# Group normalisation, 1x1-convolution self-attention over head pairs, output projection, residual add

A Trainium2 kernel in raw Bass, and a series of changes to it. Each change is traced through the code, then its result is given.

The kernel runs one body per head pair, with loops over batches and pairs and separate plans for the `start`, `loop`, `last`, `first` and `final` bodies. Each body has 16 steps. In a step the tensor engine forms scores in `ps_s` and accumulates values in `ps_o`, the scalar engine takes exponentials, the vector engine splits the low parts and normalises, and GpSimd adds the denominators and the residual. Smaller tiles (`qk`, `v`, `t`, `max`, `turn`, `den`, `avg`, `out`) share four PSUM side banks; `side_plan` lists them and `assign_banks` places them, so that every engine counts `side_ready` and `side_free` from the same tables. Operands are split into a high and a low float32r part, and the row maximum enters the scores through row `D` of `qb`. Semaphores alone order the engines, and the sync engine streams weights and input behind them.

## The inputs

The reference program's inputs, by name, type and shape:

~~~text
x: float32 [8, 768, 32, 32]
L0_conv_in_proj_w: float32 [2304, 768]
L0_conv_in_proj_b: float32 [2304]
L0_conv_out_proj_w: float32 [768, 768]
L0_conv_out_proj_b: float32 [768]
~~~

## The kernel

This version passes the check below.

~~~python
from contextlib import ExitStack
import concourse.bass as bass
from concourse import mybir
F32 = mybir.dt.float32
F32R = mybir.dt.float32r
ALU = mybir.AluOpType
ACT = mybir.ActivationFunctionType
AX_X = mybir.AxisListType.X
P = 128
HALF = 512
D = 64
GROUPS = 32
GN_EPS = 1e-5
SIDES = 4
V_BANK, TURN_BANKS = 1, (2, 3)
SCALE = 0.125
def side_plan(kind, CT):
    def whole(name, *indices):
        return [(name, i, 0, CT) for i in indices]
    def slots(name, i, first, end):
        return [(name, i, first, end)]
    def mix(a, b):
        return [x for k in range(max(len(a), len(b))) for x in a[k:k + 1] + b[k:k + 1]]
    def out(*indices):
        return [] if kind == "start" else whole("out", *indices)
    last, later, more = kind == "last", kind != "start", kind != "final"
    plan = [
        whole("t", 0) + slots("qk", 0, 0, 3),
        slots("qk", 0, 3, CT) + later * whole("den", 1) + last * whole("avg", 0),
        last * whole("avg", 1) + slots("qk", 1, 0, 3) + whole("max", 0),
        slots("qk", 1, 3, CT) + whole("max", 2),
        whole("max", 4, 6) + whole("t", 1) + whole("max", 1, 3),
        mix(out(0, 1, 2, 3), whole("max", 5, 7, 8, 9)),
        mix(out(4, 5, 6, 7), whole("max", 10, 11, 12, 13)),
        whole("max", 14) + out(8) + whole("max", 15) + out(9) + whole("turn", 0, 1) + out(10, 11),
        more * slots("qk", 0, 0, 4),
        more * slots("qk", 0, 4, CT) + whole("den", 0),
    ]
    if more:
        v = [[("v", i, j, j + 1) for j in range(CT)] for i in range(2)]
        plan += [
            slots("qk", 1, 0, 4) + whole("max", 0),
            slots("qk", 1, 4, CT) + whole("max", 2) + v[0][0:1] + whole("max", 4),
            mix(whole("max", 6, 1, 3, 5), v[0][1:4]),
            mix(whole("max", 7, 8, 9, 10), v[0][4:] + v[1][0:1]),
            mix(whole("max", 11, 12, 13, 14), v[1][1:3]),
            whole("max", 15) + v[1][3:5] + whole("turn", 0, 1) + v[1][5:],
        ]
    return plan + [[]] * (16 - len(plan))
def assign_banks(plan, CT):
    reading = {"qk": 3, "v": 1, "t": 1}
    banks, writing, free, at = {}, [False] * SIDES, [0] * SIDES, 0
    for g, step in enumerate(plan):
        for name, i, first, end in step:
            key = (name, i, g // 8 if name in ("qk", "max", "turn") else 0)
            if first == 0:
                bank = min((free[k], k) for k in range(SIDES) if not writing[k])[1]
                banks[key], writing[bank] = bank, True
            if end == CT:
                writing[banks[key]] = False
            if name != "avg":
                at += 1
                free[banks[key]] = at + reading.get(name, 0)
    if ("v", 1, 0) in banks:
        part = max(key[2] for key in banks)
        number = {banks["turn", k, part]: TURN_BANKS[k] for k in range(2)}
        number.setdefault(banks["v", 1, 0], V_BANK)
        others = set(range(SIDES)) - set(number.values())
        number.update(zip(sorted(set(range(SIDES)) - set(number)), sorted(others)))
        banks = {key: number[bank] for key, bank in banks.items()}
    return banks
def ended(step, CT):
    return [(name, i) for name, i, _, end in step if end == CT]
def conv_attention_kernel(nc, x, w_all, b_qkv, b_out, group_mean, out):
    B, C, S = x.shape
    CT = C // P
    PAIRS = C // P
    KT = S // P
    NH = S // HALF
    STEPS = 2 * KT
    LAG = 2
    UNIT = CT * P
    OUTS = CT * NH
    Y_RING = 4
    MAXES = KT * NH
    assert S == NH * HALF and NH == 2 and D * 2 == P
    w_hi_dram = nc.dram_tensor("w_hi_scratch", [PAIRS * 4, P, UNIT], F32, kind="Internal").ap()
    w_lo_dram = nc.dram_tensor("w_lo_scratch", [PAIRS * 4, P, UNIT], F32, kind="Internal").ap()
    x_dram = x.rearrange("b (p j) s -> b p j s", j=CT)
    out_dram = out.rearrange("b (p j) s -> b p j s", j=CT)
    PROLOGUE = [[("avg", k) for k in range(2)], [("qk", i) for i in range(2)], [("v", i) for i in range(2)],
                [("max", i) for i in range(MAXES)], [("turn", i) for i in range(2)]]
    PLANS = {kind: side_plan(kind, CT) for kind in ("start", "loop", "last", "first", "final")}
    PLANS["prologue"] = [[(name, i, 0, CT) for tiles in PROLOGUE for name, i in tiles]]
    BANKS = {kind: assign_banks(plan, CT) for kind, plan in PLANS.items()}
    USES = {kind: [list(banks.values()).count(bank) for bank in range(SIDES)] for kind, banks in BANKS.items()}
    OUT_ORDER = [i for step in PLANS["loop"] for name, i in ended(step, CT) if name == "out"]
    BANKS["epilogue"] = {("den", 1, 0): 0, **{("out", i, 0): (k + 1) % SIDES for k, i in enumerate(OUT_ORDER)}}
    class Sides:
        def __init__(self, kind, base):
            self.kind, self.base, self.at = kind, base, [0] * SIDES
        def next(self, name, i, part=0):
            bank = BANKS[self.kind][name, i, part if name in ("qk", "max", "turn") else 0]
            self.at[bank] += 1
            return bank, self.base[bank] + (self.at[bank] - 1)
    def sides_of(n, b, kind):
        if kind == "prologue":
            return Sides(kind, [0] * SIDES)
        if kind == "start":
            return Sides(kind, USES["prologue"])
        more = [USES["last"][k] - USES["loop"][k] for k in range(SIDES)]
        base = [USES["prologue"][k] + USES["start"][k] + (n - 1) * USES["loop"][k] + b * more[k] for k in range(SIDES)]
        if kind == "epilogue":
            base = [base[k] - USES["loop"][k] + USES["final"][k] for k in range(SIDES)]
        return Sides(kind, base)
    with ExitStack() as ctx:
        def sb(name, shape, dt=F32):
            return ctx.enter_context(nc.sbuf_tensor(name, shape, dt))
        def sem(name):
            return ctx.enter_context(nc.semaphore(name))
        y = sb("y", [P, CT, S])
        xs = sb("xs", [P, 2, S])
        xh = sb("xh", [P, CT, S], F32R)
        xl = sb("xl", [P, CT, S], F32R)
        wqk = [sb(f"wqk_{x}", [P, CT, P], F32R) for x in ("h", "l")]
        wv = [sb(f"wv_{x}", [P, CT, P], F32R) for x in ("h", "l")]
        wo = [sb(f"wo_{x}", [P, CT, P], F32R) for x in ("h", "l")]
        qa = sb("qa", [P, 2, S], F32R)
        ka = sb("ka", [P, 2, S], F32R)
        qb = sb("qb", [P, 2, S], F32R)
        kb = sb("kb", [P, 2, S], F32R)
        v_t = sb("v_t", [P, S])
        v = sb("v", [P, KT, 2, P], F32R)
        p_f = sb("p_f", [P, 2, S])
        p_h = sb("p_h", [P, 2, S], F32R)
        p_l = sb("p_l", [P, 2, S], F32R)
        sums = sb("sums", [P, 2, S])
        o_bot = sb("o_bot", [P, HALF])
        o_sum = sb("o_sum", [P, HALF])
        o_rcp = sb("o_rcp", [P, HALF])
        o_n = sb("o_n", [P, S])
        oh = sb("oh", [P, S], F32R)
        ol = sb("ol", [P, S], F32R)
        y_part = sb("y_part", [P, Y_RING, HALF])
        mx = sb("mx", [P, NH, KT])
        mx_row = sb("mx_row", [P, KT])
        ident = sb("ident", [P, P])
        ones = sb("ones", [P, D])
        bqk = sb("bqk", [P, 2])
        bv = sb("bv", [P, 1])
        bout = sb("bout", [P, CT])
        gmean = sb("gmean", [P, P])
        st = sb("st", [P, CT * NH, 6])
        mv = sb("mv", [P, 2])
        g_mean = sb("g_mean", [P, 1])
        g_diff = sb("g_diff", [P, 1])
        g_sq = sb("g_sq", [P, 1])
        g_var = sb("g_var", [P, 1])
        g_rstd = sb("g_rstd", [P, 1])
        minus_half = sb("minus_half", [P, 1])
        ps_s = ctx.enter_context(nc.psum_tensor("ps_s", [P, S], F32))
        ps_o = ctx.enter_context(nc.psum_tensor("ps_o", [P, S], F32))
        side = [ctx.enter_context(nc.psum_tensor(f"side{k}", [P, HALF], F32)) for k in range(SIDES)]
        consts_in = sem("consts_in")
        w_raw_in = [sem(f"w_raw_in{i}") for i in range(2)]
        w_split_out = [sem(f"w_split_out{i}") for i in range(2)]
        wqk_in = sem("wqk_in")
        wv_in = sem("wv_in")
        wo_in = sem("wo_in")
        y_in = sem("y_in")
        y_stored = sem("y_stored")
        xs_in = [sem(f"xs_in{i}") for i in range(2)]
        consts_set = sem("consts_set")
        w_hi_done = sem("w_hi_done")
        w_lo_done = sem("w_lo_done")
        side_ready = [sem(f"side_ready{k}") for k in range(SIDES)]
        side_free = [sem(f"side_free{k}") for k in range(SIDES)]
        stats_done = sem("stats_done")
        gn_step = sem("gn_step")
        gn_rstd = sem("gn_rstd")
        x_cent = sem("x_cent")
        x_hi = sem("x_hi")
        x_lo = sem("x_lo")
        qk_hi = sem("qk_hi")
        v_hi = sem("v_hi")
        max_done = sem("max_done")
        scores = sem("scores")
        p_done = sem("p_done")
        p_hi = sem("p_hi")
        p_lo = sem("p_lo")
        p_sum = sem("p_sum")
        pv = sem("pv")
        bot = sem("bot")
        o_added = sem("o_added")
        o_norm = sem("o_norm")
        o_hi = sem("o_hi")
        o_lo = sem("o_lo")
        y_added = sem("y_added")
        block = ctx.enter_context(nc.Block())
        def wait(eng, s, value):
            if not isinstance(value, int) or value > 0:
                eng.wait_ge(s, value)
        def loop(eng, body):
            body(0, 0, 0, "start")
            with eng.Fori(0, B - 1) as b:
                with eng.Fori(1, PAIRS - 1) as pr:
                    body(b * PAIRS + pr, pr, b, "loop")
                body(b * PAIRS + PAIRS - 1, PAIRS - 1, b, "last")
                body((b + 1) * PAIRS, 0, b + 1, "first")
            with eng.Fori(1, PAIRS - 1) as pr:
                body((B - 1) * PAIRS + pr, pr, B - 1, "loop")
            body(B * PAIRS - 1, PAIRS - 1, B - 1, "final")
        def next_pair(pair):
            return (pair + 1) % PAIRS if isinstance(pair, int) else pair + 1
        @block.sync
        def _(sp):
            def load_slot(b, j, ring, waits=()):
                src = x_dram[b, :, j, :]
                if not isinstance(b, int):
                    sp.lower_val(src.offset * 4)
                for _, value in waits:
                    if not isinstance(value, int):
                        sp.lower_val(value)
                for s, value in waits:
                    sp.wait_ge(s, value)
                sp.dma_start(xs[:, ring, :], src).then_inc(xs_in[ring], 16)
            def load_unit(tiles, done, pair, which, waits=(), bias=None):
                u = pair * 4 + which
                pairs = [(t[:].bitcast(F32), d[u].rearrange("p (j n) -> p j n", j=CT))
                         for t, d in zip(tiles, (w_hi_dram, w_lo_dram))]
                if bias is not None:
                    pairs.append((bias, b_qkv[pair * 3 + which]))
                if not isinstance(u, int):
                    for _, src in pairs:
                        sp.lower_val(src.offset * 4)
                for _, value in waits:
                    if not isinstance(value, int):
                        sp.lower_val(value)
                for s, value in waits:
                    sp.wait_ge(s, value)
                for dst, src in pairs:
                    sp.dma_start(dst, src).then_inc(done, 16)
            sp.dma_start(bout[:], b_out).then_inc(consts_in, 16)
            sp.dma_start(gmean[:], group_mean).then_inc(consts_in, 16)
            third = CT // 2
            raw = [y[:, third * i:third * (i + 1), :].rearrange("p j s -> p (j s)") for i in range(2)]
            split = [[t[:, third * i:third * (i + 1), :].rearrange("p j s -> p (j s)").bitcast(F32).rearrange(
                "p (u n) -> p u n", u=4) for i in range(2)] for t in (xh, xl)]
            for i in range(PAIRS + 1):
                if i < PAIRS:
                    if i >= 2:
                        sp.wait_ge(w_lo_done, i - 1)
                    sp.dma_start(raw[i % 2], w_all[i]).then_inc(w_raw_in[i % 2], 16)
                    if i >= 2:
                        sp.wait_ge(stats_done, i - 1)
                    load_slot(0, i, i % 2)
                if i >= 1:
                    k = i - 1
                    sp.wait_ge(w_lo_done, i)
                    for d, t in ((w_hi_dram, split[0]), (w_lo_dram, split[1])):
                        sp.dma_start(d[4 * k:4 * k + 4].rearrange("u p n -> p u n"), t[k % 2]).then_inc(w_split_out[k % 2], 16)
            for i in range(2):
                sp.wait_ge(w_split_out[i], 32 * (PAIRS // 2))
            load_unit(wqk, wqk_in, 0, 0, bias=bqk[:, 0:1])
            load_unit(wv, wv_in, 0, 2, bias=bv[:])
            load_unit(wo, wo_in, 0, 3)
            for j in range(CT):
                load_slot(0, j, j % 2, [(stats_done, CT) if j < 2 else (x_lo, j - 1)])
            sp.dma_start(y[:], x_dram[0]).then_inc(y_in, 16)
            load_unit(wqk, wqk_in, 0, 1, [(qk_hi, 3)], bqk[:, 1:2])
            def body(n, pair, b, kind):
                q = next_pair(pair)
                nxt = kind != "final"
                stats = kind in ("loop", "last") and not (isinstance(b, int) and b == B - 1)
                if stats:
                    if kind == "loop":
                        load_slot(b + 1, pair - 1, 0, [(x_lo, (b + 1) * CT), (stats_done, b * CT + pair + CT - 1)])
                    else:
                        load_slot(b + 1, CT - 2, 0, [(stats_done, (b + 1) * CT + CT - 2)])
                        load_slot(b + 1, CT - 1, 1)
                if nxt:
                    load_unit(wv, wv_in, q, 2, [(v_hi, 2 * n + 1)], bv[:])
                if kind == "last":
                    for j in range(2):
                        load_slot(b + 1, j, j, [(stats_done, (b + 2) * CT)])
                if nxt:
                    load_unit(wqk, wqk_in, q, 0, [(qk_hi, 8 * n + 7)], bqk[:, 0:1])
                if kind == "last":
                    for j in range(2, CT):
                        load_slot(b + 1, j, j % 2, [(x_lo, (b + 1) * CT + j - 1)])
                if kind == "first":
                    dst = out_dram[b - 1]
                    sp.lower_val(dst.offset * 4)
                    sp.wait_ge(y_added, n * OUTS)
                    sp.dma_start(dst, y[:]).then_inc(y_stored, 16)
                if kind != "start":
                    load_unit(wo, wo_in, pair, 3, [(y_added, n * OUTS)])
                if nxt:
                    load_unit(wqk, wqk_in, q, 1, [(qk_hi, 8 * n + 11)], bqk[:, 1:2])
                if kind == "first":
                    src = x_dram[b]
                    sp.lower_val(src.offset * 4)
                    sp.wait_ge(y_stored, b * 16)
                    sp.dma_start(y[:], src).then_inc(y_in, 16)
            loop(sp, body)
            sp.wait_ge(y_added, B * PAIRS * OUTS)
            sp.dma_start(out_dram[B - 1], y[:]).then_inc(y_stored, 16)
            sp.wait_ge(y_stored, 16 * B)
        @block.gpsimd
        def _(pool):
            nc.gpsimd.memset(ident[:], 0.0).then_inc(consts_set, 1)
            pool.wait_ge(consts_set, 1)
            nc.gpsimd.affine_select(out=ident[:], in_=ident[:], compare_op=ALU.not_equal, fill=1.0, base=0,
                                    pattern=[[-1, P]], channel_multiplier=1).then_inc(consts_set, 1)
            pool.wait_ge(consts_set, 2)
            nc.gpsimd.memset(ones[:], 1.0).then_inc(consts_set, 1)
            pool.wait_ge(consts_set, 3)
            nc.gpsimd.memset(minus_half[:], -0.5).then_inc(consts_set, 1)
            pool.wait_ge(consts_set, 4)
            nc.gpsimd.memset(kb[D:D + 1, :, :].bitcast(F32), 1.0).then_inc(consts_set, 1)
            pool.wait_ge(consts_set, 5)
            def read_side(sides, name, i, part, n, b):
                bank, used = sides.next(name, i, part)
                if name == "avg" and i == 1:
                    pool.wait_ge(side_free[bank], used + 1)
                    nc.gpsimd.tensor_tensor(g_rstd[:], g_var[:], minus_half[:], ALU.pow).then_inc(gn_rstd, 1)
                elif name == "out":
                    if i == OUT_ORDER[0]:
                        pool.wait_ge(y_in, 16 * (b + 1))
                    pool.wait_ge(side_free[bank], used + 1)
                    j, half = i // NH, slice((i % NH) * HALF, (i % NH + 1) * HALF)
                    nc.gpsimd.tensor_tensor(y[:, j, half], y[:, j, half], y_part[:, OUT_ORDER.index(i) % Y_RING, :],
                                            ALU.add).then_inc(y_added, 1)
            sides = sides_of(0, 0, "prologue")
            for tiles in PROLOGUE:
                for name, i in tiles:
                    read_side(sides, name, i, 0, 0, 0)
            def body(n, pair, b, kind):
                sides = sides_of(n, b, kind)
                for g, step in enumerate(PLANS[kind]):
                    h, t = g // KT, g % KT
                    if t >= 1:
                        pool.wait_ge(p_done, n * STEPS + g + 1)
                        if t == 1:
                            wait(pool, o_norm, 2 * n - 1 + h)
                        else:
                            pool.wait_ge(p_sum, (n * 2 + h) * (KT - 1) + t - 1)
                        first = p_f[:, (g - 1) % 2, :] if t == 1 else sums[:, h, :]
                        nc.gpsimd.tensor_tensor(sums[:, h, :], first, p_f[:, g % 2, :], ALU.add).then_inc(p_sum, 1)
                    for name, i in ended(step, CT):
                        read_side(sides, name, i, h, n - 1, b - 1 if kind == "first" else b)
            loop(pool, body)
            sides = sides_of(B * PAIRS, B - 1, "epilogue")
            sides.next("den", 1)
            for i in OUT_ORDER:
                read_side(sides, "out", i, 0, B * PAIRS - 1, B - 1)
        @block.scalar
        def _(act):
            act.wait_ge(consts_in, 32)
            third = CT // 2
            for i in range(PAIRS):
                act.wait_ge(w_raw_in[i % 2], 16 * (i // 2 + 1))
                if i >= 2:
                    act.wait_ge(w_split_out[i % 2], 32 * (i // 2))
                part = slice(third * (i % 2), third * (i % 2 + 1))
                nc.scalar.activation(xh[:, part, :], y[:, part, :], ACT.Copy).then_inc(w_hi_done, 1)
            for i in range(2):
                act.wait_ge(w_split_out[i], 32 * (PAIRS // 2))
            def normalise_hi(b, j):
                act.wait_ge(x_cent, b * CT + j + 1)
                nc.scalar.activation(xh[:, j, :], xs[:, j % 2, :], ACT.Copy).then_inc(x_hi, 1)
            def read_side(sides, name, i, part, n, h, last_part):
                bank, used = sides.next(name, i, part)
                ps, half = side[bank], slice(i * HALF, (i + 1) * HALF)
                if name == "qk":
                    act.wait_ge(side_ready[bank], used + 1)
                    bias = bqk[:, h:h + 1]
                    for rows, first, second in ((slice(0, D), qa[0:D], qa[D:P]), (slice(D, P), ka[0:D], kb[0:D])):
                        nc.scalar.activation(first[:, h, half], ps[rows, :], ACT.Identity, bias=bias[rows])
                        nc.scalar.activation(second[:, h, half], ps[rows, :], ACT.Identity, bias=bias[rows]).then_inc(qk_hi, 1)
                elif name == "v":
                    act.wait_ge(side_ready[bank], used + 1)
                    nc.scalar.activation(v_t[:, half], ps[:], ACT.Identity, bias=bv[:]).then_inc(side_free[bank], 1)
                elif name == "t":
                    act.wait_ge(side_ready[bank], used + 1)
                    nc.scalar.activation(v[:, 4 * i:4 * i + 4, :, 0:D], ps[:].rearrange("p (t h d) -> p t h d", t=4, h=2),
                                         ACT.Copy).then_inc(v_hi, 1)
                elif name == "turn":
                    act.wait_ge(side_ready[bank], used + 1)
                    nc.scalar.activation(qb[D:D + 1, h, half], ps[0:1, :], ACT.Copy, scale=-1.0).then_inc(side_free[bank], 1)
                elif name == "out":
                    order = OUT_ORDER.index(i)
                    if order >= Y_RING:
                        act.wait_ge(y_added, n * OUTS + order + 1 - Y_RING)
                    act.wait_ge(side_ready[bank], used + 1)
                    bias = bout[:, i // NH:i // NH + 1] if last_part else 0.0
                    nc.scalar.activation(y_part[:, order % Y_RING, :], ps[:], ACT.Identity, bias=bias).then_inc(side_free[bank], 1)
            def move_bottom(n, h):
                act.wait_ge(pv, n * STEPS + h * KT + KT)
                for i in range(NH):
                    last = nc.scalar.activation(o_bot[D * i:D * i + D, :], ps_o[D:P, i * HALF:(i + 1) * HALF], ACT.Copy)
                last.then_inc(bot, 1)
            def out_high(n):
                act.wait_ge(o_norm, 2 * n + 2)
                nc.scalar.activation(oh[:], o_n[:], ACT.Copy).then_inc(o_hi, 1)
            sides = sides_of(0, 0, "prologue")
            for tiles in PROLOGUE:
                for name, i in tiles:
                    read_side(sides, name, i, 0, 0, 0, False)
                if tiles[0][0] == "avg":
                    for j in range(CT):
                        normalise_hi(0, j)
            def body(n, pair, b, kind):
                sides = sides_of(n, b, kind)
                def read_step(g, step):
                    for name, i in ended(step, CT):
                        ahead = name == "v" or g >= KT
                        read_side(sides, name, i, g // KT, n - 1 if name == "out" else n, 0 if ahead else 1, kind == "first")
                for g, step in enumerate(PLANS[kind]):
                    act.wait_ge(scores, n * STEPS + g + 1)
                    wait(act, p_lo, n * STEPS + g - 1)
                    wait(act, p_sum, n * 2 * (KT - 1) + ((g - 2) // KT) * (KT - 1) + max((g - 2) % KT, 1))
                    nc.scalar.activation(p_f[:, g % 2, :], ps_s[:], ACT.Exp, scale=SCALE).then_inc(p_done, 1)
                    if g == 1 and kind != "start":
                        move_bottom(n - 1, 1)
                    if g == KT + 1:
                        move_bottom(n, 0)
                    wait(act, pv, n * STEPS + g - 1)
                    nc.scalar.activation(p_h[:, g % 2, :], ps_s[:], ACT.Exp, scale=SCALE).then_inc(p_hi, 1)
                    if g == 3 and kind != "start":
                        out_high(n - 1)
                    if kind == "last" and 3 <= g < 3 + CT:
                        normalise_hi(b + 1, g - 3)
                    read_step(g, step)
            loop(act, body)
            n = B * PAIRS
            sides = sides_of(n, B - 1, "epilogue")
            sides.next("den", 1)
            move_bottom(n - 1, 1)
            out_high(n - 1)
            for i in OUT_ORDER:
                read_side(sides, "out", i, 0, n - 1, 1, True)
        @block.vector
        def _(dve):
            def slot_statistics(b, j, ring, loads):
                dve.wait_ge(xs_in[ring], loads * 16)
                for i in range(NH):
                    c = j * NH + i
                    dst = st[:, c, :] if isinstance(c, int) else st[:, bass.ds(c, 1), :]
                    last = nc.vector.bn_stats(dst, xs[:, ring, i * HALF:(i + 1) * HALF])
                last.then_inc(stats_done, 1)
            def centre(b, j):
                if j == 0:
                    dve.wait_ge(gn_rstd, b + 1)
                if isinstance(b, int):
                    before = CT // 2
                else:
                    before = CT + (b - 1) * 8 + CT - 1 if j % 2 == 0 else CT + (b - 1) * 4 + 1
                dve.wait_ge(xs_in[j % 2], (before + j // 2 + 1) * 16)
                x_slot = xs[:, j % 2, :]
                nc.vector.tensor_scalar(x_slot, x_slot, g_mean[:], g_rstd[:], ALU.subtract, ALU.mult).then_inc(x_cent, 1)
            def normalise_lo(b, j):
                dve.wait_ge(x_hi, b * CT + j + 1)
                nc.vector.tensor_tensor(xl[:, j, :], xs[:, j % 2, :], xh[:, j, :].bitcast(F32), ALU.subtract).then_inc(x_lo, 1)
            def read_side(sides, name, i, part, n, h, b):
                bank, used = sides.next(name, i, part)
                ps, half = side[bank], slice(i * HALF, (i + 1) * HALF)
                if name == "qk":
                    tile = (2 * n + h) * NH + i
                    bias = bqk[:, h:h + 1]
                    dve.wait_ge(qk_hi, 2 * tile + 1)
                    nc.vector.scalar_tensor_tensor(qb[0:D, h, half], ps[0:D, :], bias[0:D], qa[0:D, h, half].bitcast(F32),
                                                   ALU.add, ALU.subtract)
                    dve.wait_ge(qk_hi, 2 * tile + 2)
                    nc.vector.scalar_tensor_tensor(ka[D:P, h, half], ps[D:P, :], bias[D:P], ka[0:D, h, half].bitcast(F32),
                                                   ALU.add, ALU.subtract).then_inc(side_free[bank], 1)
                elif name == "t":
                    dve.wait_ge(v_hi, n * NH + i + 1)
                    nc.vector.tensor_tensor(v[:, 4 * i:4 * i + 4, :, D:P], ps[:].rearrange("p (t h d) -> p t h d", t=4, h=2),
                                            v[:, 4 * i:4 * i + 4, :, 0:D].bitcast(F32), ALU.subtract).then_inc(side_free[bank], 1)
                elif name == "max":
                    dve.wait_ge(side_ready[bank], used + 1)
                    nc.vector.tensor_reduce(mx[:, i % NH, i // NH:i // NH + 1], ps[:], AX_X, ALU.max).then_inc(side_free[bank], 1)
                    if i == MAXES - 1:
                        dve.wait_ge(side_free[bank], used + 1)
                        nc.vector.tensor_tensor(mx_row[:], mx[:, 0, :], mx[:, 1, :], ALU.max).then_inc(max_done, 1)
                elif name == "den":
                    dve.wait_ge(side_ready[bank], used + 1)
                    nc.vector.reciprocal(o_rcp[:, 0:HALF // 2], ps[:, 0:HALF // 2])
                elif name == "avg":
                    dve.wait_ge(side_ready[bank], used + 1)
                    if i == 0:
                        nc.vector.tensor_copy(g_mean[:], ps[:, 0:1]).then_inc(side_free[bank], 1)
                        dve.wait_ge(side_free[bank], used + 1)
                        nc.vector.tensor_tensor(g_diff[:], mv[:, 0:1], g_mean[:], ALU.subtract).then_inc(gn_step, 1)
                        dve.wait_ge(gn_step, b * 3 + 2)
                        nc.vector.scalar_tensor_tensor(g_sq[:], g_diff[:], g_diff[:], mv[:, 1:2],
                                                       ALU.mult, ALU.add).then_inc(gn_step, 1)
                    else:
                        nc.vector.tensor_scalar(g_var[:], ps[:, 0:1], GN_EPS, None, ALU.add).then_inc(side_free[bank], 1)
                return bank, used + 1
            def probability_low(n, g):
                dve.wait_ge(p_hi, n * STEPS + g + 1)
                wait(dve, pv, n * STEPS + g - 1)
                nc.vector.tensor_tensor(p_l[:, g % 2, :], p_f[:, g % 2, :], p_h[:, g % 2, :].bitcast(F32),
                                        ALU.subtract).then_inc(p_lo, 1)
            def add_bottom(n, h):
                dve.wait_ge(bot, n * 2 + h + 1)
                for i in range(NH):
                    last = nc.vector.tensor_tensor(o_sum[D * i:D * i + D, :], ps_o[0:D, i * HALF:(i + 1) * HALF],
                                                   o_bot[D * i:D * i + D, :], ALU.add)
                last.then_inc(o_added, 1)
            def invert_rest(den):
                bank, _ = den
                nc.vector.reciprocal(o_rcp[:, HALF // 2:], side[bank][:, HALF // 2:]).then_inc(side_free[bank], 1)
            def normalise_out(n, h, inverted):
                dve.wait_ge(side_free[inverted[0]], inverted[1])
                dve.wait_ge(o_added, n * 2 + h + 1)
                for i in range(NH):
                    last = nc.vector.tensor_tensor(o_n[D * h:D * h + D, i * HALF:(i + 1) * HALF], o_sum[D * i:D * i + D, :],
                                                   o_rcp[D * i:D * i + D, :], ALU.mult)
                last.then_inc(o_norm, 1)
            def out_low(n):
                dve.wait_ge(o_hi, n + 1)
                nc.vector.tensor_tensor(ol[:], o_n[:], oh[:].bitcast(F32), ALU.subtract).then_inc(o_lo, 1)
            third = CT // 2
            for i in range(PAIRS):
                part = slice(third * (i % 2), third * (i % 2 + 1))
                dve.wait_ge(w_hi_done, i + 1)
                if i >= 2:
                    dve.wait_ge(w_split_out[i % 2], 32 * (i // 2))
                nc.vector.tensor_tensor(xl[:, part, :], y[:, part, :], xh[:, part, :].bitcast(F32),
                                        ALU.subtract).then_inc(w_lo_done, 1)
                slot_statistics(0, i, i % 2, i // 2 + 1)
            for i in range(2):
                dve.wait_ge(w_split_out[i], 32 * (PAIRS // 2))
            dve.wait_ge(stats_done, CT)
            nc.vector.bn_aggr(mv[:], st[:]).then_inc(gn_step, 1)
            sides = sides_of(0, 0, "prologue")
            for tiles in PROLOGUE:
                for name, i in tiles:
                    read_side(sides, name, i, 0, 0, 0, 0)
                if tiles[0][0] == "avg":
                    for j in range(CT):
                        centre(0, j)
                        normalise_lo(0, j)
            def body(n, pair, b, kind):
                sides = sides_of(n, b, kind)
                state = {}
                def read_step(g, step):
                    for name, i in ended(step, CT):
                        if g < KT:
                            free = read_side(sides, name, i, 0, n, 1, b + 1)
                        else:
                            free = read_side(sides, name, i, 1, n + 1, 0, b + 1)
                        if name == "den":
                            state["den"] = free
                stats = kind in ("loop", "last") and not (isinstance(b, int) and b == B - 1)
                for g, step in enumerate(PLANS[kind]):
                    if kind == "last" and g == 1:
                        dve.wait_ge(stats_done, (b + 2) * CT)
                    if g >= 1:
                        probability_low(n, g - 1)
                    elif kind != "start":
                        probability_low(n - 1, STEPS - 1)
                    if g == 2 and kind != "start":
                        invert_rest(state["den"])
                        normalise_out(n - 1, 1, state["den"])
                    if g == KT + 2:
                        invert_rest(state["den"])
                        normalise_out(n, 0, state["den"])
                    if g == 1 and kind != "start":
                        add_bottom(n - 1, 1)
                    if g == KT + 1:
                        add_bottom(n, 0)
                    if kind == "last" and g == 1:
                        nc.vector.bn_aggr(mv[:], st[:]).then_inc(gn_step, 1)
                    if kind == "last" and 3 <= g < 3 + CT:
                        centre(b + 1, g - 3)
                    read_step(g, step)
                    if g == 4 and kind != "start":
                        out_low(n - 1)
                    if kind == "last" and 3 <= g < 3 + CT:
                        normalise_lo(b + 1, g - 3)
                    if stats and kind == "loop" and g == KT:
                        slot_statistics(b + 1, pair - 1, 0, CT + b * 8 + pair)
                    if stats and kind == "last" and g == 0:
                        slot_statistics(b + 1, CT - 2, 0, CT + b * 8 + CT - 1)
                        slot_statistics(b + 1, CT - 1, 1, CT + b * 4 + 1)
            loop(dve, body)
            n = B * PAIRS
            sides = sides_of(n, B - 1, "epilogue")
            probability_low(n - 1, STEPS - 1)
            add_bottom(n - 1, 1)
            den = read_side(sides, "den", 1, 0, n, 1, 0)
            invert_rest(den)
            normalise_out(n - 1, 1, den)
            out_low(n - 1)
        @block.tensor
        def _(pe):
            pe.wait_ge(consts_set, 5)
            pe.wait_ge(consts_in, 32)
            ready, newest = {}, {}
            def write_side(sides, piece, part, n, h, b, fresh_x):
                name, i, first, end = piece
                if first == 0:
                    bank, used = sides.next(name, i, part)
                    wait(pe, side_free[bank], used)
                    ready[name, i] = bank, used + 1
                    newest[bank] = name, i
                bank = ready[name, i][0]
                ps, half = side[bank], slice(i * HALF, (i + 1) * HALF)
                if name in ("qk", "v"):
                    w = wqk if name == "qk" else wv
                    if first == 0 and i == 0:
                        if name == "qk":
                            pe.wait_ge(wqk_in, 48 * (2 * n + h + 1))
                        else:
                            pe.wait_ge(wv_in, 48 * (n + 1))
                    for j in range(first, end):
                        if fresh_x and name == "qk" and i == 0:
                            pe.wait_ge(x_lo, b * CT + j + 1)
                        for k, (ww, xx) in enumerate(((w[0], xh), (w[0], xl), (w[1], xh))):
                            last = nc.tensor.matmul(ps[:], ww[:, j, :], xx[:, j, half], start=(j == 0 and k == 0),
                                                    stop=(j == CT - 1 and k == 2))
                elif name == "t":
                    for t in range(4):
                        last = nc.tensor.transpose(ps[:, t * P:(t + 1) * P], v_t[:, (4 * i + t) * P:(4 * i + t + 1) * P], ident[:])
                elif name == "max":
                    wait_ready(("qk", max(i // NH // 4, i % NH)))
                    t, keys = i // NH, slice((i % NH) * HALF, (i % NH + 1) * HALF)
                    last = nc.tensor.matmul(ps[:], qa[:, h, t * P:(t + 1) * P], ka[:, h, keys], start=True, stop=True)
                elif name == "turn":
                    if i == 0:
                        pe.wait_ge(max_done, 2 * n + h + 1)
                    for t in range(4):
                        last = nc.tensor.transpose(ps[0:1, t * P:(t + 1) * P], mx_row[:, 4 * i + t:4 * i + t + 1], ident[:])
                elif name == "den":
                    pe.wait_ge(p_sum, (n * 2 + h + 1) * (KT - 1))
                    for k in range(NH):
                        last = nc.tensor.matmul(ps[D * k:D * k + D, :], ones[:], sums[:, h, k * HALF:(k + 1) * HALF],
                                                start=True, stop=True)
                elif name == "avg":
                    pe.wait_ge(gn_step, b * 3 + 1 + 2 * i)
                    last = nc.tensor.matmul(ps[:, 0:1], gmean[:], mv[:, 0:1] if i == 0 else g_sq[:], start=True, stop=True)
                elif name == "out":
                    if i == OUT_ORDER[0]:
                        pe.wait_ge(wo_in, 32 * (n + 1))
                        pe.wait_ge(o_lo, n + 1)
                    j, cols = i // NH, slice((i % NH) * HALF, (i % NH + 1) * HALF)
                    for k, (ww, oo) in enumerate(((wo[0], oh), (wo[0], ol), (wo[1], oh))):
                        last = nc.tensor.matmul(ps[:], ww[:, j, :], oo[:, cols], start=(k == 0), stop=(k == 2))
                if end == CT:
                    last.then_inc(side_ready[bank], 1)
            def wait_ready(*tiles):
                for tile in tiles:
                    bank, count = ready[tile]
                    if newest[bank] == tile:
                        pe.wait_ge(side_free[bank], count)
            def score_step(n, g):
                h, t = g // KT, g % KT
                wait(pe, p_hi, n * STEPS + g)
                keys = slice(t * P, (t + 1) * P)
                for kk, qq, rows in ((ka, qa, P), (kb, qb, D + 1)):
                    for i in range(NH):
                        last = nc.tensor.matmul(ps_s[:, i * HALF:(i + 1) * HALF], kk[0:rows, h, keys],
                                                qq[0:rows, h, i * HALF:(i + 1) * HALF],
                                                start=(rows == P), stop=(rows != P))
                last.then_inc(scores, 1)
            def value_step(n, g):
                h, t = g // KT, g % KT
                if g in (0, KT // 2):
                    wait_ready(("t", t // 4))
                if t == 0:
                    wait(pe, o_added, n * 2 + h)
                pe.wait_ge(p_hi, n * STEPS + g + 1)
                for k, pp in enumerate((p_h, p_l)):
                    if k == 1:
                        pe.wait_ge(p_lo, n * STEPS + g + 1)
                    for i in range(NH):
                        last = nc.tensor.matmul(ps_o[:, i * HALF:(i + 1) * HALF], v[:, t, h, :],
                                                pp[:, g % 2, i * HALF:(i + 1) * HALF],
                                                start=(t == 0 and k == 0), stop=(t == KT - 1 and k == 1))
                last.then_inc(pv, 1)
            sides = sides_of(0, 0, "prologue")
            for tiles in PROLOGUE:
                for name, i in tiles:
                    write_side(sides, (name, i, 0, CT), 0, 0, 0, 0, True)
            def body(n, pair, b, kind):
                sides = sides_of(n, b, kind)
                def write_step(g, step):
                    k = g // KT
                    for piece in step:
                        name = piece[0]
                        if name == "avg":
                            write_side(sides, piece, k, n, 0, b + 1, False)
                        elif name == "den":
                            write_side(sides, piece, k, n - piece[1], piece[1], b, False)
                        elif name == "out":
                            write_side(sides, piece, k, n - 1, 0, b, False)
                        elif k == 0:
                            write_side(sides, piece, k, n, 1, b, False)
                        else:
                            write_side(sides, piece, k, n + 1, 0, b + 1, kind == "last")
                for g, step in enumerate(PLANS[kind]):
                    if g == 0:
                        for bank in TURN_BANKS:
                            pe.wait_ge(side_free[bank], sides.base[bank])
                    if g == KT:
                        wait_ready(("turn", 0), ("turn", 1))
                    score_step(n, g)
                    if g >= LAG:
                        value_step(n, g - LAG)
                    elif kind != "start":
                        value_step(n - 1, STEPS + g - LAG)
                    if g == 0:
                        pe.wait_ge(side_free[V_BANK], sides.base[V_BANK])
                    write_step(g, step)
            loop(pe, body)
            n = B * PAIRS
            sides = sides_of(n, B - 1, "epilogue")
            for g in range(STEPS - LAG, STEPS):
                value_step(n - 1, g)
            write_side(sides, ("den", 1, 0, CT), 0, n - 1, 1, B - 1, False)
            for i in OUT_ORDER:
                write_side(sides, ("out", i, 0, CT), 0, n - 1, 0, B - 1, False)
def kernel(x, L0_conv_in_proj_w, L0_conv_in_proj_b, L0_conv_out_proj_w, L0_conv_out_proj_b):
    import numpy as np
    import concourse.bacc as bacc
    from concourse.bass_utils import run_bass_kernel_spmd
    x = np.asarray(x)
    B, C, H, W = x.shape
    S, CT, PAIRS = H * W, C // P, C // P
    w_in = np.asarray(L0_conv_in_proj_w).reshape(3, PAIRS, 2, D, P, CT)
    w_qk = w_in[0:2].transpose(1, 4, 2, 5, 0, 3)
    w_qk = w_qk.reshape(PAIRS, P, 2 * CT * P)
    w_v = w_in[2].transpose(0, 3, 4, 1, 2).reshape(PAIRS, P, CT * P)
    w_out = np.asarray(L0_conv_out_proj_w).reshape(P, CT, PAIRS, P)
    w_out = w_out.transpose(2, 3, 1, 0).reshape(PAIRS, P, CT * P)
    b_in = np.asarray(L0_conv_in_proj_b).reshape(3, PAIRS, 2, D)
    b_qk = b_in[0:2].transpose(1, 2, 0, 3).reshape(PAIRS, 2, P)
    b_v = b_in[2].reshape(PAIRS, 1, P)
    arrays = {
        "x_dram": np.ascontiguousarray(x.reshape(B, C, S)),
        "w_all_dram": np.ascontiguousarray(np.concatenate([w_qk, w_v, w_out], axis=2)),
        "b_qkv_dram": np.ascontiguousarray(np.concatenate([b_qk, b_v], axis=1).reshape(PAIRS * 3, P, 1)),
        "b_out_dram": np.ascontiguousarray(np.asarray(L0_conv_out_proj_b).reshape(P, CT)),
        "group_mean_dram": np.kron(np.eye(GROUPS), np.full((P // GROUPS, P // GROUPS), GROUPS / P)).astype(np.float32),
    }
    nc = bacc.Bacc("TRN2", target_bir_lowering=False, num_devices=1)
    args = [nc.dram_tensor(n, a.shape, mybir.dt.from_np(a.dtype), kind="ExternalInput").ap() for n, a in arrays.items()]
    out = nc.dram_tensor("out_dram", (B, C, S), F32, kind="ExternalOutput").ap()
    conv_attention_kernel(nc, *args, out)
    r = run_bass_kernel_spmd(nc, [arrays], core_ids=[0])
    return r.results[0]["out_dram"].reshape(B, C, H, W)
~~~

## The check

Each version is built for the chip and then run in the instruction-level simulator with its race detector on. The run must end, and the outputs must be finite and agree with the reference within bounds. A version can fail by a data race (a PSUM bank conflict among them), a semaphore race, a deadlock, NaN or inf, wrong values, a read of memory that it has not written, or a refusal by the build. The simulator fills memory that was never written with NaN and refuses most reads of bytes that still belong to an earlier tile.

## Change 1, to the kernel above

~~~diff
--- before.py
+++ after.py
@@ -30,11 +30,11 @@
         last * whole("avg", 1) + slots("qk", 1, 0, 3) + whole("max", 0),
         slots("qk", 1, 3, CT) + whole("max", 2),
         whole("max", 4, 6) + whole("t", 1) + whole("max", 1, 3),
-        mix(out(0, 1, 2, 3), whole("max", 5, 7, 8, 9)),
-        mix(out(4, 5, 6, 7), whole("max", 10, 11, 12, 13)),
-        whole("max", 14) + out(8) + whole("max", 15) + out(9) + whole("turn", 0, 1) + out(10, 11),
-        more * slots("qk", 0, 0, 4),
-        more * slots("qk", 0, 4, CT) + whole("den", 0),
+        mix(whole("max", 5, 7, 8, 9), out(0, 1, 2)),
+        mix(whole("max", 10, 11, 12, 13), out(3, 4, 5)),
+        whole("max", 14, 15) + out(6, 7) + whole("turn", 0, 1) + out(8),
+        mix(more * slots("qk", 0, 0, 3), out(9, 10, 11)),
+        more * slots("qk", 0, 3, CT) + whole("den", 0),
     ]
     if more:
         v = [[("v", i, j, j + 1) for j in range(CT)] for i in range(2)]
@@ -319,11 +319,14 @@
             pool.wait_ge(consts_set, 4)
             nc.gpsimd.memset(kb[D:D + 1, :, :].bitcast(F32), 1.0).then_inc(consts_set, 1)
             pool.wait_ge(consts_set, 5)
+            inverted = []
             def read_side(sides, name, i, part, n, b):
                 bank, used = sides.next(name, i, part)
                 if name == "avg" and i == 1:
                     pool.wait_ge(side_free[bank], used + 1)
                     nc.gpsimd.tensor_tensor(g_rstd[:], g_var[:], minus_half[:], ALU.pow).then_inc(gn_rstd, 1)
+                elif name == "den":
+                    inverted.append((bank, used + 1))
                 elif name == "out":
                     if i == OUT_ORDER[0]:
                         pool.wait_ge(y_in, 16 * (b + 1))
@@ -331,6 +334,16 @@
                     j, half = i // NH, slice((i % NH) * HALF, (i % NH + 1) * HALF)
                     nc.gpsimd.tensor_tensor(y[:, j, half], y[:, j, half], y_part[:, OUT_ORDER.index(i) % Y_RING, :],
                                             ALU.add).then_inc(y_added, 1)
+            def normalise_out(n, h, inverted):
+                pool.wait_ge(side_free[inverted[0]], inverted[1])
+                pool.wait_ge(o_added, n * 2 + h + 1)
+                for i in range(NH):
+                    last = nc.gpsimd.tensor_tensor(o_n[D * h:D * h + D, i * HALF:(i + 1) * HALF], o_sum[D * i:D * i + D, :],
+                                                   o_rcp[D * i:D * i + D, :], ALU.mult)
+                last.then_inc(o_norm, 1)
+            def out_low(n):
+                pool.wait_ge(o_hi, n + 1)
+                nc.gpsimd.tensor_tensor(ol[:], o_n[:], oh[:].bitcast(F32), ALU.subtract).then_inc(o_lo, 1)
             sides = sides_of(0, 0, "prologue")
             for tiles in PROLOGUE:
                 for name, i in tiles:
@@ -347,11 +360,19 @@
                             pool.wait_ge(p_sum, (n * 2 + h) * (KT - 1) + t - 1)
                         first = p_f[:, (g - 1) % 2, :] if t == 1 else sums[:, h, :]
                         nc.gpsimd.tensor_tensor(sums[:, h, :], first, p_f[:, g % 2, :], ALU.add).then_inc(p_sum, 1)
+                    if g == 2 and kind != "start":
+                        normalise_out(n - 1, 1, inverted[-1])
+                    if g == 3 and kind != "start":
+                        out_low(n - 1)
+                    if g == KT + 2:
+                        normalise_out(n, 0, inverted[-1])
                     for name, i in ended(step, CT):
                         read_side(sides, name, i, h, n - 1, b - 1 if kind == "first" else b)
             loop(pool, body)
             sides = sides_of(B * PAIRS, B - 1, "epilogue")
-            sides.next("den", 1)
+            read_side(sides, "den", 1, 0, B * PAIRS - 1, B - 1)
+            normalise_out(B * PAIRS - 1, 1, inverted[-1])
+            out_low(B * PAIRS - 1)
             for i in OUT_ORDER:
                 read_side(sides, "out", i, 0, B * PAIRS - 1, B - 1)
         @block.scalar
@@ -513,16 +534,6 @@
             def invert_rest(den):
                 bank, _ = den
                 nc.vector.reciprocal(o_rcp[:, HALF // 2:], side[bank][:, HALF // 2:]).then_inc(side_free[bank], 1)
-            def normalise_out(n, h, inverted):
-                dve.wait_ge(side_free[inverted[0]], inverted[1])
-                dve.wait_ge(o_added, n * 2 + h + 1)
-                for i in range(NH):
-                    last = nc.vector.tensor_tensor(o_n[D * h:D * h + D, i * HALF:(i + 1) * HALF], o_sum[D * i:D * i + D, :],
-                                                   o_rcp[D * i:D * i + D, :], ALU.mult)
-                last.then_inc(o_norm, 1)
-            def out_low(n):
-                dve.wait_ge(o_hi, n + 1)
-                nc.vector.tensor_tensor(ol[:], o_n[:], oh[:].bitcast(F32), ALU.subtract).then_inc(o_lo, 1)
             third = CT // 2
             for i in range(PAIRS):
                 part = slice(third * (i % 2), third * (i % 2 + 1))
@@ -565,10 +576,8 @@
                         probability_low(n - 1, STEPS - 1)
                     if g == 2 and kind != "start":
                         invert_rest(state["den"])
-                        normalise_out(n - 1, 1, state["den"])
                     if g == KT + 2:
                         invert_rest(state["den"])
-                        normalise_out(n, 0, state["den"])
                     if g == 1 and kind != "start":
                         add_bottom(n - 1, 1)
                     if g == KT + 1:
@@ -578,8 +587,6 @@
                     if kind == "last" and 3 <= g < 3 + CT:
                         centre(b + 1, g - 3)
                     read_step(g, step)
-                    if g == 4 and kind != "start":
-                        out_low(n - 1)
                     if kind == "last" and 3 <= g < 3 + CT:
                         normalise_lo(b + 1, g - 3)
                     if stats and kind == "loop" and g == KT:
@@ -594,8 +601,6 @@
             add_bottom(n - 1, 1)
             den = read_side(sides, "den", 1, 0, n, 1, 0)
             invert_rest(den)
-            normalise_out(n - 1, 1, den)
-            out_low(n - 1)
         @block.tensor
         def _(pe):
             pe.wait_ge(consts_set, 5)
~~~

The change moves normalise_out and out_low from the vector engine to GpSimd, passing the den bank and count through inverted, and reorders the out, max and qk tiles in side_plan. Two things are to be checked: whether inverted[-1] names the right side_free bank and count at each normalise_out, and whether GpSimd has finished reading o_sum and o_rcp before the vector engine's next add_bottom or reciprocal overwrites them.

`den` 0 ends in step 9, where GpSimd's `read_side` appends its bank and `used + 1`, one step before `normalise_out(n, 0, inverted[-1])`; `den` 1 ends in step 1, before the call at step 2. Both entries are the right ones. `den` 1's matmul and, in the next body, the scalar engine's `move_bottom(n, 1)` come after `p_sum` 14(n + 1). GpSimd issues the step 10 multiply before the sums of steps 11 to 15 in that count, and each core works in order, so `o_sum` and `o_rcp` are read in time; for the step 2 multiply the count is 14n + 7.

The third place is GpSimd itself. In `start`, step 10's add into `sums` reads 128 partitions. `normalise_out(0, 0)` follows on `side_free` and `o_added`, and `den` 0 needed only `p_sum` 7. Its `i = 1` multiply writes `o_n[0:64]` from `o_sum[64:128]`, so core 0 reads partitions 64–79. The Trainium skill's GPSIMD page gives these to core 4 and says consecutive Pool instructions are no barrier between cores. Core 4 may still be reading them for the add: an unordered clash of two cores.

Verdict: it fails with a data race.

Result: the version failed with a data race.

~~~text
RaceCondition: Serialization hazard (Pool instruction with Q7 core 4 reading SBUF partitions 64-79 then Pool instruction with Q7 core 0 reading SBUF partitions 64-79): the earlier instruction is Pool instruction #20 and engine Pool is only synchronized with Pool instructions through #19 when the current instruction issues; two Q7 cores both reading, or both writing, the same 16 SBUF partitions at the same time can corrupt data and hang the Pool engine (seen on trn2 hardware). Make the Pool engine wait for the earlier instruction's completion before it issues the current one.
Earlier instruction:
I-492 :  PL TensorTensor wait:S[p_sum]>=8 out=[dt.float32@sums_set+1024:[[2048, 128], [1, 1024]]] in=[dt.float32@sums_set+1024:[[2048, 128], [1, 1024]], dt.float32@p_f_set:[[2048, 128], [1, 1024]]] op=AluOpType.add  update:S[p_sum]++1
[cut]
~~~

## Change 2, to the kernel above

~~~diff
--- before.py
+++ after.py
@@ -30,11 +30,11 @@
         last * whole("avg", 1) + slots("qk", 1, 0, 3) + whole("max", 0),
         slots("qk", 1, 3, CT) + whole("max", 2),
         whole("max", 4, 6) + whole("t", 1) + whole("max", 1, 3),
-        mix(out(0, 1, 2, 3), whole("max", 5, 7, 8, 9)),
-        mix(out(4, 5, 6, 7), whole("max", 10, 11, 12, 13)),
-        whole("max", 14) + out(8) + whole("max", 15) + out(9) + whole("turn", 0, 1) + out(10, 11),
-        more * slots("qk", 0, 0, 4),
-        more * slots("qk", 0, 4, CT) + whole("den", 0),
+        mix(whole("max", 5, 7, 8, 9), out(0, 1, 2)),
+        mix(whole("max", 10, 11, 12, 13), out(3, 4, 5)),
+        whole("max", 14, 15) + out(6, 7) + whole("turn", 0, 1) + out(8),
+        mix(more * slots("qk", 0, 0, 3), out(9, 10, 11)),
+        more * slots("qk", 0, 3, CT) + whole("den", 0),
     ]
     if more:
         v = [[("v", i, j, j + 1) for j in range(CT)] for i in range(2)]
@@ -331,6 +331,9 @@
                     j, half = i // NH, slice((i % NH) * HALF, (i % NH + 1) * HALF)
                     nc.gpsimd.tensor_tensor(y[:, j, half], y[:, j, half], y_part[:, OUT_ORDER.index(i) % Y_RING, :],
                                             ALU.add).then_inc(y_added, 1)
+            def out_low(n):
+                pool.wait_ge(o_hi, n + 1)
+                nc.gpsimd.tensor_tensor(ol[:], o_n[:], oh[:].bitcast(F32), ALU.subtract).then_inc(o_lo, 1)
             sides = sides_of(0, 0, "prologue")
             for tiles in PROLOGUE:
                 for name, i in tiles:
@@ -427,11 +430,11 @@
                         move_bottom(n, 0)
                     wait(act, pv, n * STEPS + g - 1)
                     nc.scalar.activation(p_h[:, g % 2, :], ps_s[:], ACT.Exp, scale=SCALE).then_inc(p_hi, 1)
-                    if g == 3 and kind != "start":
-                        out_high(n - 1)
                     if kind == "last" and 3 <= g < 3 + CT:
                         normalise_hi(b + 1, g - 3)
                     read_step(g, step)
+                    if g == 3 and kind != "start":
+                        out_high(n - 1)
             loop(act, body)
             n = B * PAIRS
             sides = sides_of(n, B - 1, "epilogue")
~~~

The change reorders the out, max and qk tiles in side_plan so that some out tiles fall in step 8, adds an out_low definition on GpSimd, and moves the scalar engine's out_high after read_step. Two things are to be checked: whether all engines agree on banks and side_ready and side_free counts under the new order, and whether out_high's later o_hi leaves no circular wait with out_low and the out tiles.

`assign_banks` passes over any bank whose `writing` flag is set, so `qk` 0 keeps its bank from step 8 to step 9 and `out` 9, 10 and 11 between them use others. The tensor engine calls `sides.next` at `first == 0` and the readers call it in `ended` order, and per bank both orders coincide. In step 8 readers pass part 1, but `next` uses part 0 for `out`. `first` and `loop` plans are equal and `last` adds only two `avg` tiles, which `sides_of` counts. `OUT_ORDER` is 0 to 11 wherever `out` occurs. The counts agree.

GpSimd's `out_low` has no call, so the vector engine still raises `o_lo` once per pair. At step 3 the scalar engine's `read_step` waits for `qk` 1, written in the tensor engine's steps 2 and 3; `out_high` then waits for `o_norm` 2n, raised in the vector engine's step 2. The vector engine's `out_low` follows `read_step` of step 4, whose `max` and `t` 1 tiles are written in the tensor engine's step 4. The tensor engine first waits for `o_lo` at step 5, before `out` 0. No wait points back.

Verdict: it passes the check.

Result: the version passed the check.

## Change 3, on top of change 2

~~~diff
--- before.py
+++ after.py
@@ -319,11 +319,14 @@
             pool.wait_ge(consts_set, 4)
             nc.gpsimd.memset(kb[D:D + 1, :, :].bitcast(F32), 1.0).then_inc(consts_set, 1)
             pool.wait_ge(consts_set, 5)
+            inverted = []
             def read_side(sides, name, i, part, n, b):
                 bank, used = sides.next(name, i, part)
                 if name == "avg" and i == 1:
                     pool.wait_ge(side_free[bank], used + 1)
                     nc.gpsimd.tensor_tensor(g_rstd[:], g_var[:], minus_half[:], ALU.pow).then_inc(gn_rstd, 1)
+                elif name == "den":
+                    inverted.append((bank, used + 1))
                 elif name == "out":
                     if i == OUT_ORDER[0]:
                         pool.wait_ge(y_in, 16 * (b + 1))
@@ -331,6 +334,13 @@
                     j, half = i // NH, slice((i % NH) * HALF, (i % NH + 1) * HALF)
                     nc.gpsimd.tensor_tensor(y[:, j, half], y[:, j, half], y_part[:, OUT_ORDER.index(i) % Y_RING, :],
                                             ALU.add).then_inc(y_added, 1)
+            def normalise_out(n, h, inverted):
+                pool.wait_ge(side_free[inverted[0]], inverted[1])
+                pool.wait_ge(o_added, n * 2 + h + 1)
+                for i in range(NH):
+                    last = nc.gpsimd.tensor_tensor(o_n[D * h:D * h + D, i * HALF:(i + 1) * HALF], o_sum[D * i:D * i + D, :],
+                                                   o_rcp[D * i:D * i + D, :], ALU.mult)
+                last.then_inc(o_norm, 1)
             def out_low(n):
                 pool.wait_ge(o_hi, n + 1)
                 nc.gpsimd.tensor_tensor(ol[:], o_n[:], oh[:].bitcast(F32), ALU.subtract).then_inc(o_lo, 1)
@@ -350,11 +360,19 @@
                             pool.wait_ge(p_sum, (n * 2 + h) * (KT - 1) + t - 1)
                         first = p_f[:, (g - 1) % 2, :] if t == 1 else sums[:, h, :]
                         nc.gpsimd.tensor_tensor(sums[:, h, :], first, p_f[:, g % 2, :], ALU.add).then_inc(p_sum, 1)
+                    if g == 2 and kind != "start":
+                        normalise_out(n - 1, 1, inverted[-1])
+                    if g == 3 and kind != "start":
+                        out_low(n - 1)
+                    if g == KT + 2:
+                        normalise_out(n, 0, inverted[-1])
                     for name, i in ended(step, CT):
                         read_side(sides, name, i, h, n - 1, b - 1 if kind == "first" else b)
             loop(pool, body)
             sides = sides_of(B * PAIRS, B - 1, "epilogue")
-            sides.next("den", 1)
+            read_side(sides, "den", 1, 0, B * PAIRS - 1, B - 1)
+            normalise_out(B * PAIRS - 1, 1, inverted[-1])
+            out_low(B * PAIRS - 1)
             for i in OUT_ORDER:
                 read_side(sides, "out", i, 0, B * PAIRS - 1, B - 1)
         @block.scalar
@@ -430,11 +448,11 @@
                         move_bottom(n, 0)
                     wait(act, pv, n * STEPS + g - 1)
                     nc.scalar.activation(p_h[:, g % 2, :], ps_s[:], ACT.Exp, scale=SCALE).then_inc(p_hi, 1)
+                    if g == 3 and kind != "start":
+                        out_high(n - 1)
                     if kind == "last" and 3 <= g < 3 + CT:
                         normalise_hi(b + 1, g - 3)
                     read_step(g, step)
-                    if g == 3 and kind != "start":
-                        out_high(n - 1)
             loop(act, body)
             n = B * PAIRS
             sides = sides_of(n, B - 1, "epilogue")
@@ -508,6 +526,7 @@
                 nc.vector.tensor_tensor(p_l[:, g % 2, :], p_f[:, g % 2, :], p_h[:, g % 2, :].bitcast(F32),
                                         ALU.subtract).then_inc(p_lo, 1)
             def add_bottom(n, h):
+                wait(dve, o_norm, n * 2 + h)
                 dve.wait_ge(bot, n * 2 + h + 1)
                 for i in range(NH):
                     last = nc.vector.tensor_tensor(o_sum[D * i:D * i + D, :], ps_o[0:D, i * HALF:(i + 1) * HALF],
@@ -581,8 +600,6 @@
                     if kind == "last" and 3 <= g < 3 + CT:
                         centre(b + 1, g - 3)
                     read_step(g, step)
-                    if g == 4 and kind != "start":
-                        out_low(n - 1)
                     if kind == "last" and 3 <= g < 3 + CT:
                         normalise_lo(b + 1, g - 3)
                     if stats and kind == "loop" and g == KT:
@@ -597,8 +614,6 @@
             add_bottom(n - 1, 1)
             den = read_side(sides, "den", 1, 0, n, 1, 0)
             invert_rest(den)
-            normalise_out(n - 1, 1, den)
-            out_low(n - 1)
         @block.tensor
         def _(pe):
             pe.wait_ge(consts_set, 5)
~~~

The change adds normalise_out and out_low calls on GpSimd, removes the vector engine's out_low calls and its epilogue normalise_out, puts out_high back before read_step, and makes add_bottom wait on o_norm. Two things are to be checked: whether add_bottom's o_norm wait protects o_sum without a circular wait between the vector engine and GpSimd, and whether o_rcp is rewritten by the next den reciprocal only after GpSimd's normalise_out has read it.

`add_bottom(0, 0)` would wait for `o_norm` 0, which `wait` drops. It raises `o_added`, `invert_rest` raises `side_free`, and GpSimd's `normalise_out` needs only those two, so no circle forms. The vector engine's own calls at steps 2 and `KT + 2` remain, however, so each half but the last adds 2 to `o_norm`, and a wait for 1 does not show that GpSimd has read `o_sum`.

`den` 1's matmul waits for `p_sum` 14(n + 1), and GpSimd issues the step 10 multiply before the sums of steps 11 to 15. By the Trainium skill's GPSIMD page a core finishes its share before it starts the next instruction, so `o_rcp` is read in time.

`o_n` decides. At step 10 of `start` both engines wait for the same `side_free` count and `o_added` 1, then multiply into `o_n[0:64, 0:512]`. The vector engine's last tie to GpSimd is `p_sum` 7. The two writes are unordered: a data race. GpSimd's `i = 1` multiply also lets cores 0–3 read partitions 64–127 behind the unawaited add, but it is issued one multiply later.

Verdict: it fails with a data race.

Result: the version failed with a data race.

~~~text
RaceCondition: Single-core race (core 0)
WRITE(o_n) without proper synchronization with prior op WRITE(o_n) which is Pool instruction #21, but this WRITE is only synchronized with Pool instructions through #18.
Prior Instruction I-495 :  PL TensorTensor wait:S[o_added]>=1 out=[dt.float32@o_n_set:[[1024, 64], [1, 512]]] in=[dt.float32@o_sum_set:[[512, 64], [1, 512]], dt.float32@o_rcp_set:[[512, 64], [1, 512]]] op=AluOpType.mult 
Current Instruction I-3344 : DVE TensorTensor wait:S[o_added]>=1 out=[dt.float32@o_n_set:[[1024, 64], [1, 512]]] in=[dt.float32@o_sum_set:[[512, 64], [1, 512]], dt.float32@o_rcp_set:[[512, 64], [1, 512]]] op=AluOpType.mult 
~~~
